# A change to a kernel

A Trainium2 kernel in raw Bass. Each change is traced through the code before it is run; then its result is given, and at the end why.

## The inputs

From the reference program:

~~~python
kernel_name = 'mk_xattn_ffn_d4_seqx_r8_3d7530'
~~~

The reference program's inputs, by name, type and shape:

~~~text
x: float32 [64, 64, 128]
ctx_1024: float32 [64, 64, 128]
L0_xattn_Wq: float32 [128, 128]
L0_xattn_bq: float32 [128]
L0_xattn_Wk: float32 [128, 128]
L0_xattn_bk: float32 [128]
L0_xattn_Wv: float32 [128, 128]
L0_xattn_bv: float32 [128]
L0_xattn_Wo: float32 [128, 128]
L0_xattn_bo: float32 [128]
L0_ffn_router_w: float32 [8, 128]
L0_ffn_expert_w1: float32 [8, 512, 128]
L0_ffn_expert_b1: float32 [8, 512]
L0_ffn_expert_w2: float32 [8, 128, 512]
L0_ffn_expert_b2: float32 [8, 128]
L1_xattn_Wq: float32 [128, 128]
L1_xattn_bq: float32 [128]
L1_xattn_Wk: float32 [128, 128]
L1_xattn_bk: float32 [128]
L1_xattn_Wv: float32 [128, 128]
L1_xattn_bv: float32 [128]
L1_xattn_Wo: float32 [128, 128]
L1_xattn_bo: float32 [128]
L1_ffn_router_w: float32 [16, 128]
L1_ffn_router_b: float32 [16]
L1_ffn_w1: float32 [16, 128, 512]
L1_ffn_b1: float32 [16, 512]
L1_ffn_w2: float32 [16, 512, 128]
L1_ffn_b2: float32 [16, 128]
L2_xattn_igate_w: float32 [8, 384]
L2_xattn_igate_b: float32 [8]
L2_xattn_fgate_w: float32 [8, 384]
L2_xattn_fgate_b: float32 [8]
L2_xattn_out_w: float32 [128]
L2_ffn_Wr: float32 [8, 128]
L2_ffn_W1: float32 [8, 128, 512]
L2_ffn_b1: float32 [8, 512]
L2_ffn_W2: float32 [8, 512, 128]
L2_ffn_b2: float32 [8, 128]
L2_ffn_fw1: float32 [128, 512]
L2_ffn_fb1: float32 [512]
L2_ffn_fw2: float32 [512, 128]
L2_ffn_fb2: float32 [128]
L3_xattn_Wq: float32 [128, 128]
L3_xattn_bq: float32 [128]
L3_xattn_Wk: float32 [128, 128]
L3_xattn_bk: float32 [128]
L3_xattn_Wv: float32 [128, 128]
L3_xattn_bv: float32 [128]
L3_xattn_Wo: float32 [128, 128]
L3_xattn_bo: float32 [128]
L3_ffn_w1: float32 [512, 128]
L3_ffn_conv_w: float32 [512, 1, 3]
L3_ffn_conv_b: float32 [512]
L3_ffn_w2: float32 [128, 512]
~~~

## The kernel

This version passes the check below. Parts that the changes do not touch are left out, as marked.

~~~python
import numpy as np
from contextlib import ExitStack
import concourse.bass as bass
from concourse import mybir
FP32 = mybir.dt.float32
BF16 = mybir.dt.bfloat16
F16 = mybir.dt.float16
I32 = mybir.dt.int32
U32 = mybir.dt.uint32
ALU = mybir.AluOpType
ACT = mybir.ActivationFunctionType
AX = mybir.AxisListType
B, S, C = 64, 64, 128
TOK = B * S
P = 128
TILES = TOK // P
GT = 4
GROUP = GT * P
NG = TILES // GT
PAIRS = GT
LN_EPS = 1e-5
# ... lines 22 to 27 stand in the diff
    def done(self, instruction):
        self.n += 1
# ... lines 30 to 32 left out
    def step(self, instruction):
        self.done(instruction)
        self.sync()
class Kit:
    def __init__(self, nc, A, ctx):
        self.nc, self.A = nc, A
        sb = lambda name, shape, dt=FP32: ctx.enter_context(nc.sbuf_tensor(name, shape, dt))
        self.X = sb("residual", [P, TILES, C])
        self.token = sb("token", [P, TILES])
        self.experts_in = ctx.enter_context(nc.semaphore("experts_in"))
# ... lines 43 to 48 stand in the diff
        self.ones = sb("ones", [P, P])
        self.not_earlier = sb("not_earlier", [P, P])
        self.iota = sb("iota", [P, P])
        self.ones16, self.not_earlier16 = sb("ones16", [P, P], F16), sb("not_earlier16", [P, P], F16)
        self.gate = sb("gate", [P, TOP_K, TILES])
        self.iota_by = sb("iota_by", [P, P, GT * TOP_K], F16)
        self.token_by = sb("token_by", [P, TILES, TOP_K], F16)
        self.slot_back = sb("slot_back", [P, TILES, TOP_K], I32)
    def passed(self, engine):
        engine.sem_inc(self.marks, 1)
def scoped(nc, stack, tag):
    sb = lambda name, shape, dt=FP32: stack.enter_context(nc.sbuf_tensor(f"{tag}_{name}", shape, dt))
    ps = lambda name, shape, dt=FP32: stack.enter_context(nc.psum_tensor(f"{tag}_{name}", shape, dt))
# ... lines 62 to 67 left out
    def sem(name):
        taken.append(nc.alloc_semaphore(name=f"{tag}_{name}"))
        return taken[-1]
# ... lines 71 to 84 left out
class Inputs:
    def __init__(self, kit, sem):
        self.kit, self.ident_in, self.loaded = kit, sem("ident_in"), sem("loaded")
        self.x_in = [sem(f"x_in{g}") for g in range(NG)]
    def load_x(self, sp, groups):
        x = self.kit.A["x"].rearrange("(t p) c -> p t c", p=P)
        for g in groups:
            sp.dma_start(self.kit.X[:, g * GT:(g + 1) * GT, :], x[:, g * GT:(g + 1) * GT, :]).then_inc(self.x_in[g], 16)
    def load_constants(self, sp):
        kit, A = self.kit, self.kit.A
# ... lines 95 to 99 left out
        kit, nc = self.kit, self.kit.nc
# ... lines 101 to 105 left out
class Fetched:
    RING = 2 * GT
    def __init__(self, kit, tag, sb, sem):
        self.kit, self.nc, self.rows_there = kit, kit.nc, MOES[tag].tiles * P
        self.rows = sb("rows", [P, self.RING, TOP_K, C])
        self.halved, self.added = sem("halved"), sem("added")
        self.here = [sem(f"here{i}") for i in range(self.RING)]
    def fetch(self, pool, f):
        slot = f % self.RING
        if f >= self.RING:
            pool.wait_ge(self.added, (f - self.RING) // 2 + 1)
# ... lines 117 to 120 left out
    def add(self, v, pair):
# ... lines 122 to 131 left out
        ins.then_inc(self.added, 1)
def mha(kit, tag, experts=None, ahead=None, ternary=None):
    nc, A = kit.nc, kit.A
    H, DH = 16, C // 16
    HH, HP, VW = H // 2, H // 2, 2 * DH + 2
# ... lines 137 to 152 stand in the diff
        O, OT = [sb(f"O{i}", [P, HP, 2, DH]) for i in range(2)], sb("OT", [C, P])
        ysb = [sb(f"ysb{i}", [P, C]) for i in range(2)]
        p_s = [ps(f"p_s{i}", [P, H * S]) for i in range(2)]
        p_j, p_t, p_o, p_y = (ps(n, [P, 512]) for n in ("p_j", "p_t", "p_o", "p_y"))
# ... lines 157 to 162 stand in the diff
            sem(n) for n in "s_ps mx_ready d_ready t_ps pT_ready o_ps rs_ready o_ready oT_ps oT_ready y_ps y_out y_added".split())
        X = kit.X
        results = Fetched(kit, experts, sb, sem) if experts else None
        inputs = None if experts else Inputs(kit, sem)
# ... lines 167 to 169 left out
        tile = lambda j: 0 <= j < TILES
        group_at = lambda n, lead: (n + lead) // GT if (n + lead) % GT == 0 and 0 <= (n + lead) // GT < NG else None
# ... lines 172 to 185 stand in the diff
        keys_there = lambda g: 16 * (H * (g // 2 + 1) - (0 if g % 2 else BY_POOL))
        @block.sync
        def _(sp):
            column = lambda n: A[f"{tag}_{n}"].rearrange("(c a) -> c a", a=1)
            if inputs:
                inputs.load_x(sp, range(1))
            def context(g):
                s = g % 2
                if g >= 2:
                    sp.wait_ge(v_ps, g - 1)
                sp.dma_start(cT[s][:, :], A["ctxT"][:, g * GROUP:(g + 1) * GROUP]).then_inc(ctx_in[s], 16)
            def keys(g):
# ... lines 198 to 228 stand in the diff
        def _(pool):
            def roots(g):
                pool.wait_ge(var_ready, g + 1)
                if g >= 1:
# ... lines 233 to 239 stand in the diff
            def add_y(j):
                pool.wait_ge(bo_added, j // GT + 1)
                pool.wait_ge(y_out, j + 1)
# ... lines 243 to 249 stand in the diff
                    nc.gpsimd.memset(Km[1][:, :, :], 0.0).then_inc(keys_blank[1], 1)
                for g in due(n, "rooted"):
                    roots(g)
                if inputs and n == -GT:
                    pool.wait_ge(kT_ready, 1)
                    pool.wait_ge(keys_blank[0], 1)
# ... lines 256 to 262 stand in the diff
                if inputs and n == 2 * GT:
                    inputs.lay_out(pool)
# ... lines 265 to 267 left out
        def _(act):
            def copy_y(j):
# ... lines 270 to 272 left out
                nc.scalar.activation(ysb[j % 2][:, :], p_y[:, P:P + C], ACT.Copy).then_inc(y_out, 1)
            def exponential(j, h):
                act.wait_ge(t_ps, 2 * j + h + 1)
                if h == 0 and j >= 1:
                    act.wait_ge(o_ps, j)
                nc.scalar.activation(PT[:, h * 512:(h + 1) * 512], p_t[:, :], ACT.Exp, scale=SCALE).then_inc(pT_ready, 1)
            def turned(j):
# ... lines 280 to 282 left out
                nc.scalar.activation(OT[:, :], p_y[:, 0:P], ACT.Identity, bias=bias["bv"][:, :]).then_inc(oT_ready, 1)
            def keys(g):
                act.wait_ge(k_ps, g + 1)
                if g >= 2:
                    act.wait_ge(keys_in[g % 2], keys_there(g - 2))
                nc.scalar.activation(KT[g % 2][:, :], p_j[:, :], ACT.Identity, bias=bias["bk"][:, :]).then_inc(kT_ready, 1)
            def values(g):
                if g == 0:
                    act.wait_ge(v_blank, 3)
                act.wait_ge(v_ps, g + 1)
                if g >= V_RING:
                    act.wait_ge(o_ps, GT * (g - V_RING) + GT)
                slots = V2[:, g % V_RING * NB:(g % V_RING + 1) * NB].rearrange("p (t e) i c -> p t e i c", e=2)
                for e in range(2):
                    for a in range(2):
                        ins = nc.scalar.activation(slots[a * S:(a + 1) * S, :, e, :, a * DH:(a + 1) * DH],
                                                   p_j[e * S:(e + 1) * S, :].rearrange("p (t i c) -> p t i c", t=GT, c=2 * DH)[:, :, :, a * DH:(a + 1) * DH], ACT.Copy)
                ins.then_inc(v_ready, 1)
            def normalised(g, half):
# ... lines 302 to 307 left out
                if half == 1:
                    ins.then_inc(xn_ready, 1)
            def rows_turned(g):
# ... lines 311 to 313 left out
                nc.scalar.activation(xnT[:, :], (p_j if g else p_t)[:, :], ACT.Copy).then_inc(xnT_ready, 1)
            def queries(g):
                act.wait_ge(q_ps, g + 1)
                if g >= 2:
                    act.wait_ge(s_ps, GT * (g - 2) + GT)
# ... lines 319 to 340 stand in the diff
                for g in due_keys(n):
                    keys(g)
                for g in due(n, "turned"):
# ... lines 344 to 350 stand in the diff
                        normalised(g, half)
        @block.vector
        def _(v):
            po = p_o[:, 0:HP * VW].rearrange("p (i c) -> p i c", c=VW)
# ... lines 355 to 364 left out
            def inverse_sums(j):
                v.wait_ge(o_ps, j + 1)
                nc.vector.reciprocal(rs[:, j % 2, :, :], po[:, :, 2 * DH:VW]).then_inc(rs_ready, 1)
            def weighted(j):
# ... lines 369 to 371 left out
                nc.vector.tensor_tensor(O[j % 2][:, :, :, :], po[:, :, 0:2 * DH].rearrange("p i (a c) -> p i a c", c=DH),
                                        rs[:, j % 2, :, :].unsqueeze(3).to_broadcast([P, HP, 2, DH]), ALU.mult).then_inc(o_ready, 1)
            def statistics(g):
                if inputs:
                    v.wait_ge(inputs.x_in[g], 16)
                else:
                    v.wait_ge(results.added, 2 * g + 2)
# ... lines 379 to 391 left out
            def shifts(g):
                v.wait_ge(rstd_ready, g + 1)
                if g >= 1:
                    v.wait_ge(xn_ready, g)
                nc.vector.scalar_tensor_tensor(shift[:, :], mv[:, :, 0], -1.0, rstd[:, :], ALU.mult, ALU.mult).then_inc(shift_ready, 1)
            def blank_keys(i):
                nc.vector.memset(Km[i][:, :, :], 0.0).then_inc(keys_blank[i], 1)
            if inputs:
# ... lines 400 to 410 stand in the diff
                    inverse_sums(n - 1)
# ... lines 412 to 417 left out
                for g in due(n, "centred"):
                    shifts(g)
                if results:
# ... lines 421 to 430 left out
        def _(pe):
            def scores(j):
                g, t = j // GT, j % GT
                if t == 0:
                    if BY_POOL and g == 0:
                        pe.wait_ge(first_keys_in, 16 * BY_POOL)
                    pe.wait_ge(keys_in[g % 2], keys_there(g))
                    pe.wait_ge(qT_ready, g + 1)
                if j >= 2:
                    pe.wait_ge(d_ready, j - 1)
                for b in range(2):
                    for r in range(2):
                        half = slice(r * S, (r + 1) * S)
                        ins = nc.tensor.matmul(p_s[j % 2][b * S:(b + 1) * S, r * 512:(r + 1) * 512], QT[g % 2][half, t * P + b * S:t * P + (b + 1) * S],
                                               Km[g % 2][half, :, (t * 2 + b) * S:(t * 2 + b + 1) * S], start=True, stop=True)
# ... lines 446 to 452 stand in the diff
                if weights and j + 1 == WEIGH_AT + weights.SUMMED:
                    weights.total(pe, p_o)
                for h in range(2):
                    pe.wait_ge(pT_ready, 2 * j + h + 1)
                    for i in range(4 * h, 4 * h + 4):
                        for b in range(2):
                            ins = nc.tensor.matmul(p_o[b * S:(b + 1) * S, i * VW:(i + 1) * VW], PT[:, i * P + b * S:i * P + (b + 1) * S],
                                                   V2[:, g % V_RING * NB + t * 2 + b, i, :], start=True, stop=True)
                ins.then_inc(o_ps, 1)
            def output(j):
                pe.wait_ge(oT_ready, j + 1)
                nc.tensor.matmul(p_y[:, P:P + C], OT[:, :], W["Wo"][:, :], start=True, stop=True).then_inc(y_ps, 1)
# ... lines 465 to 476 left out
            def keys(g):
# ... lines 478 to 480 left out
                if g >= 2:
                    pe.wait_ge(qT_ready, g)
# ... lines 483 to 489 stand in the diff
                ins.then_inc(v_ps, 1)
# ... lines 491 to 507 stand in the diff
                    weigh(n - 1)
# ... lines 509 to 512 left out
                for g in due(n, "asked"):
                    queries(g)
                if tile(n - 2):
# ... lines 516 to 522 stand in the diff
                if tile(n):
                    turn(n, 1)
class Moe:
    def __init__(self, routed, cap, fallback, gates):
        self.routed, self.cap, self.fallback, self.gates = routed, cap, fallback, gates
        self.experts = routed + fallback
        most = TOK * TOP_K // P + self.experts - 1
        self.tiles = most + most % 2
MOES = {
    "L0_ffn": Moe(8, None, 0, "probs_sum"),
# ... lines 533 to 537 left out
        sb, _, _ = scoped(kit.nc, st, tag + "_w")
        E = MOES[tag].experts
        kit.W1, kit.W2 = sb("w1", [C, E, FF]), sb("w2", [P, E, FK, C])
        kit.B1, kit.B2 = sb("b1", [P, E, FK]), sb("b2", [P, E, C])
        mix()
        moe(kit, tag)
def load_experts(kit, engine, tag, part=0, parts=1):
    A, E = kit.A, MOES[tag].experts
# ... lines 546 to 553 left out
def moe(kit, tag):
    nc = kit.nc
    with ExitStack() as st:
        sb, _, _ = scoped(nc, st, tag)
        r = Route()
        r.top = sb("top", [P, TILES, 8])
        r.values = r.top[:, :, 0:TOP_K]
        r.kept, r.weight, r.spread, r.spill = sb("kept", [P, 2, TILES]), sb("weight", [P, 2, TILES]), sb("spread", [P, TILES, MOES[tag].routed]), sb("spill", [P, TILES])
# ... lines 562 to 567 left out
        r.tile_expert = sb("tile_expert", [1, MOES[tag].tiles], I32)
        route(kit, tag, r)
# ... lines 570 to 575 stand in the diff
    E, R, T, Q = m.experts, m.routed, TILES, GT * TOP_K
    with ExitStack() as st:
        sb, ps, sem = scoped(nc, st, tag + "_r")
# ... lines 579 to 583 left out
        xn, xT = sb("xn", [P, T, C]), [sb(f"xT{i}", [C, GROUP]) for i in range(2)]
# ... lines 585 to 590 left out
        at = [pos, tot]
        sl, far, back, over = sb("sl", [P, 2, T]), sb("far", [P, 2, T]), sb("back", [P, 2, T]), sb("over", [P, T])
# ... lines 593 to 596 left out
        p_x, p_l = [ps(f"p_x{i}", [P, GROUP]) for i in range(2)], [ps(f"p_l{i}", [P, 512]) for i in range(2)]
        p_w, p_not, p_tot, p_rows = (ps(n, [P, 512]) for n in ("p_w", "p_not", "p_tot", "p_rows"))
        weights, wsum_ps, wsum_ready, halves_set, dve, var_ready, rstd_ready, shift_ready, spread, offset_ready = (
            sem(n) for n in "weights wsum_ps wsum_ready halves_set dve var_ready rstd_ready shift_ready spread offset_ready".split())
        xn_ready, xT_ps, xT_ready, logits_ps, lg_read, lg_ready, topped, kept, blank = (
            sem(n) for n in "xn_ready xT_ps xT_ready logits_ps lg_read lg_ready topped kept blank".split())
# ... lines 603 to 608 stand in the diff
        ROUNDS = 1 if not m.fallback else E
        ALL_TOPPED = 2 * NG + 1
        part = lambda q: slice(q * PART, (q + 1) * PART)
        group = lambda t, n: t[:, n * GT:(n + 1) * GT, :].rearrange("p t k -> p (t k)")
        @block.sync
# ... lines 614 to 623 stand in the diff
            nc.gpsimd.memset(half_powers[:, :], -0.5).then_inc(halves_set, 1)
            pool.wait_ge(halves_set, 1)
            for q in range(PARTS):
# ... lines 627 to 633 left out
                tt(offset[:, part(q), :], shift[:, part(q)].unsqueeze(2).to_broadcast(some), wsum[:, :].unsqueeze(1).to_broadcast(some), ALU.mult).then_inc(spread, 1)
                pool.wait_ge(spread, q + 1)
                tt(offset[:, part(q), :], offset[:, part(q), :], br[:, :].unsqueeze(1).to_broadcast(some), ALU.add).then_inc(offset_ready, 1)
            nc.gpsimd.memset(restart[:, :, 1:T], 1.0).then_inc(blank, 1)
            nc.gpsimd.memset(restart[:, :, 0:1], 0.0).then_inc(blank, 1)
            nc.gpsimd.memset(ones_e[:, :], 1.0).then_inc(blank, 1)
# ... lines 640 to 645 stand in the diff
            for k in range(TOP_K):
                tt(r.weight[:, k, :], r.values[:, :, k], top, ALU.subtract).then_inc(exps, 1)
        @block.scalar
        def _(act):
            for g in range(NG + 3):
                if g == 1:
                    act.wait_ge(wsum_ps, 1)
                    nc.scalar.activation(wsum[:, :], p_w[:, 0:R], ACT.Copy).then_inc(wsum_ready, 1)
                if g < NG:
# ... lines 655 to 657 left out
                    nc.scalar.activation(xT[g % 2][:, :], p_x[g % 2][:, :], ACT.Copy).then_inc(xT_ready, 1)
                if g >= 3:
                    act.wait_ge(shift_ready, (g - 3) * GT // PART + 1)
                    for t in range((g - 3) * GT, (g - 2) * GT):
                        ins = nc.scalar.activation(xn[:, t, :], X[:, t, :], ACT.Identity, bias=shift[:, t:t + 1], scale=rstd[:, t:t + 1])
                    ins.then_inc(xn_ready, 1)
# ... lines 664 to 669 stand in the diff
            for g in range(NG + 1):
                if g == 1:
                    pe.wait_ge(weights, 32)
                    nc.tensor.matmul(p_w[:, 0:R], kit.ones[:, :], wr[:, :], start=True, stop=True).then_inc(wsum_ps, 1)
                if g < NG:
                    if g >= 2:
                        pe.wait_ge(xT_ready, g - 1)
                    for j in range(GT):
                        ins = nc.tensor.transpose(p_x[g % 2][:, j * P:(j + 1) * P], X[:, g * GT + j, :], ident[:, :])
                    ins.then_inc(xT_ps, 1)
                if g >= 1:
                    t = (g - 1) % 2
                    pe.wait_ge(xT_ready, g)
                    if g >= 3:
                        pe.wait_ge(lg_read, g - 2)
                    for j in range(GT):
                        ins = nc.tensor.matmul(p_l[t][:, j * R:(j + 1) * R], xT[t][:, j * P:(j + 1) * P], wr[:, :], start=True, stop=True)
                    ins.then_inc(logits_ps, 1)
            for n in range(ROUNDS):
                pe.wait_ge(asked, n + 1)
                src = both[:, n, :] if m.fallback else both[:, :, :]
# ... lines 691 to 696 stand in the diff
                for q in range(Q):
                    ins = nc.tensor.matmul(p_rows[:, 0:m.tiles], at_row[n % 2][:, :, q], token_at[n % 2][:, :, q],
                                           start=(n == 0 and q == 0), stop=(n == NG - 1 and q == Q - 1))
# ... lines 700 to 703 left out
        def _(v):
# ... lines 705 to 800 left out
            slots, homes = sl, sl
            if m.fallback:
                slots = far
# ... lines 804 to 864 left out
def run_experts(kit, tag, r):
    nc, m = kit.nc, MOES[tag]
    T, D = m.tiles, 4
    with ExitStack() as st:
        sb, ps, sem = scoped(nc, st, tag + "_e")
# ... lines 870 to 872 left out
        p_x, p_h, p_y = ([ps(f"{n}{i}", [P, 512]) for i in range(2)] for n in ("p_x", "p_h", "p_y"))
        in_done, out_done = [sem(f"in_done{i}") for i in range(D)], [sem(f"out_done{i}") for i in range(D)]
        x_ps, xT_ready, w1_ready, h_ps, hb_ready, g_ready, y_ps, y_ready = (
# ... lines 876 to 980 left out
class Results:
    def __init__(self, kit, tag, sb, sem):
        self.kit, self.nc, self.rows_there = kit, kit.nc, MOES[tag].tiles * P
        self.rows, self.where = ([sb(f"{n}{i}", shape, dt) for i in range(2)] for n, shape, dt in (
            ("rows", [P, GT, TOP_K, C], FP32), ("where", [P, GT, TOP_K], I32)))
        self.staged, self.halved, self.added = sem("staged"), sem("halved"), sem("added")
        self.here = [[sem(f"here{i}{j}") for j in range(GT)] for i in range(2)]
# ... lines 988 to 1016 left out
def attention(kit, tag, experts, ahead):
    nc, A = kit.nc, kit.A
    SCALE = C ** -0.5
    NB = GROUP // S
    with ExitStack() as st:
        sb, ps, sem = scoped(nc, st, tag)
        w = {n: sb(n, [C, C]) for n in ("Wq", "Wk", "Wv", "Wo")}
        bias = {n: sb(n, [C, 1]) for n in ("bq", "bk", "bv")}
        bo = sb("bo", [P, C])
        cT = [sb(f"cT{i}", [C, GROUP]) for i in range(2)]
# ... lines 1027 to 1029 left out
        QT, KT, V = ([sb(f"{n}{i}", shape) for i in range(2)] for n, shape in (("QT", [C, GROUP]), ("KT", [C, GROUP]), ("V", [S, NB * C])))
        Pm, mx, su, rs = sb("Pm", [P, PAIRS, S]), sb("mx", [P, PAIRS]), sb("su", [P, PAIRS]), sb("rs", [P, PAIRS])
        PT, aT = sb("PT", [S, GROUP]), sb("aT", [C, GROUP])
        p_x, p_q, p_k, p_st, p_a, p_y = (ps(n, [P, 512]) for n in ("p_x", "p_q", "p_k", "p_st", "p_a", "p_y"))
        p_v = ps("p_v", [P, 1024])
        kv_in, rest_in, dve, var_ready, std_ready, rstd_ready = (sem(n) for n in ("kv_in", "rest_in", "dve", "var_ready", "std_ready", "rstd_ready"))
# ... lines 1036 to 1041 left out
        results = Results(kit, experts, sb, sem)
# ... lines 1043 to 1151 left out
                    nc.vector.scalar_tensor_tensor(aT[:, :], p_a[:, :], bias["bv"][:, :], xnT[:, group(m)], ALU.add, ALU.add).then_inc(a_ready, 1)
# ... lines 1153 to 1189 left out
                    nc.tensor.matmul(p_k[:, :], w["Wk"][:, :], cT[s][:, :], start=True, stop=True).then_inc(k_ps, 1)
# ... lines 1191 to 1194 left out
                        ins = nc.tensor.matmul(p_v[0:S, b * C:(b + 1) * C], cT[s][:, b * S:(b + 1) * S], w["Wv"][:, :], start=True, stop=True)
# ... lines 1196 to 1219 left out
                        ins = nc.tensor.matmul(p_y[:, j * C:(j + 1) * C], aT[:, j * P:(j + 1) * P], w["Wo"][:, :], start=False, stop=(j == GT - 1),
                                               skip_group_check=True)
# ... lines 1222 to 1232 left out
                    nc.tensor.matmul(p_q[:, :], w["Wq"][:, :], xnT[:, group(n + 1)], start=True, stop=True).then_inc(q_ps, 1)
            run(pe, step)
def mlstm(kit, tag, experts, ahead):
    nc, A = kit.nc, kit.A
    H, DH = 8, 16
    HH, HP = H // 2, H // 2
    VW = 2 * DH + 2
    NB = GROUP // S
    EPS = 1e-6
    FAR = 1e30
    HALVES, CHUNKS = 2, 8
    CHUNK = 2 * P
    ROWS = H * CHUNKS
# ... lines 1246 to 1248 left out
    with ExitStack() as st:
        sb, ps, sem = scoped(nc, st, tag)
# ... lines 1251 to 1256 left out
        QT, V2 = sb("QT", [C, TOK]), sb("V2", [P, B, HP, VW])
        left, en = [sb(f"left{i}", [P, GROUP]) for i in range(2)], sb("en", [P, HALVES, 2, H, CHUNKS])
        cT, c2 = [sb(f"cT{i}", [C, GROUP]) for i in range(2)], [sb(f"c2_{i}", [P, NB, C]) for i in range(2)]
# ... lines 1260 to 1264 left out
        Km, right = [sb(f"Km{i}", [C, NB, HH, S]) for i in range(2)], [sb(f"right{i}", [P, NB, HH, S]) for i in range(2)]
# ... lines 1266 to 1270 left out
        p_x, p_g, p_t, p_o = (ps(n, [P, 512]) for n in ("p_x", "p_g", "p_t", "p_o"))
        p_d, p_q = ps("p_d", [P, 1024]), ps("p_q", [P, 1024])
        spread_g = nc.dram_tensor(f"{tag}_spread_g", (HALVES, H, 2 * CHUNKS, 2, HH, S), FP32, kind="Internal").ap()
        rows_m = nc.dram_tensor(f"{tag}_rows_m", (HALVES, H, CHUNKS * CHUNK), FP32, kind="Internal").ap()
        consts_in, zeroed, blank, set_up = sem("consts_in"), sem("zeroed"), sem("blank"), sem("set_up")
        ctxT_in, ctx_in = [sem(f"ctxT_in{i}") for i in range(2)], [sem(f"ctx_in{i}") for i in range(2)]
        keys_in, right_in = [sem(f"keys_in{i}") for i in range(2)], [sem(f"right_in{i}") for i in range(2)]
        stored = sem("stored")
        dve, var_ready, std_ready, shift_ready, xn_ready, xT_ps, qT_ready, v_made, g_ps, kv_done = (
# ... lines 1280 to 1282 left out
        d_ps, s_ps, e_ready, c_ready, t_ps, cT_ready, o_ps, sums_ready, normed, cen_ready, sq_ready, hv_ready, root_ready, hr_ready, scaled, halves_set, last_scaled, y_added = (
            sem(n) for n in "d_ps s_ps e_ready c_ready t_ps cT_ready o_ps sums_ready normed cen_ready sq_ready hv_ready root_ready hr_ready scaled halves_set last_scaled y_added".split())
        X = kit.X
        results = Fetched(kit, experts, sb, sem)
# ... lines 1287 to 1292 left out
        def _(sp):
# ... lines 1294 to 1298 left out
            def context(g):
                s = g % 2
                if g >= 2:
                    sp.wait_ge(kv_done, g - 1)
                sp.dma_start(cT[s][:, :], A["ctxT"][:, g * GROUP:(g + 1) * GROUP]).then_inc(ctxT_in[s], 16)
                if g >= 2:
                    sp.wait_ge(v_made, g - 1)
                for twice in range(2):
                    sp.dma_start(c2[s][twice * S:(twice + 1) * S, :, :],
                                 A["ctx"][g * GROUP:(g + 1) * GROUP, :].rearrange("(b s) c -> s b c", s=S)).then_inc(ctx_in[s], 16)
# ... lines 1309 to 1324 left out
            def store(f):
                if f == 0:
                    sp.wait_ge(blank, 16 * HALVES)
                sp.wait_ge(chained, CHAIN * f + 3)
                for h in range(H):
                    at = f * ROWS + h * CHUNKS
                    sp.dma_start(spread_g[f, h, :, :, h % HH, :].rearrange("(c u) b t -> c (u b) t", u=2),
                                 minus_g[at:at + CHUNKS, :].rearrange("c (q t) -> c q t", t=S)).then_inc(stored, 16)
                sp.wait_ge(chained, CHAIN * f + 4)
                sp.dma_start(rows_m[f].rearrange("h (c x) -> (h c) x", x=CHUNK), minus_m[rows(f), :]).then_inc(stored, 16)
                sp.wait_ge(stored, 16 * (H + 1) * (f + 1))
# ... lines 1336 to 1374 left out
        def _(act):
# ... lines 1376 to 1430 left out
            def turned(j):
# ... lines 1432 to 1461 left out
        def _(v):
# ... lines 1463 to 1540 left out
            def normalise(k):
                f = k // CHUNKS
                at = 0
                def own(ins):
# ... lines 1545 to 1560 left out
            def spread(k):
# ... lines 1562 to 1607 left out
        def _(pe):
# ... lines 1609 to 1643 left out
            def scores(j):
# ... lines 1645 to 1650 left out
                at = lambda p, b, r: p[b * S:(b + 1) * S, r * 512:r * 512 + HH * S]
# ... lines 1652 to 1667 left out
            def values(j):
                u = j % 2
                pe.wait_ge(cT_ready, j + 1)
                if u == 0 and j >= 2:
                    if j == 2:
                        pe.wait_ge(fi_ready, 2 * HALVES)
                    if j >= 4:
                        pe.wait_ge(normed, NORM * (j // 2 - 2) + 3)
                for i in range(HP):
                    for b in range(2):
                        ins = nc.tensor.matmul(outs(j // 2)[b * S:(b + 1) * S, (u * HP + i) * VW:(u * HP + i + 1) * VW],
                                               CT[u][:, i * P + b * S:i * P + (b + 1) * S], V2[:, 2 * j + b, i, :], start=True, stop=True)
                ins.then_inc(o_ps, 1)
# ... lines 1681 to 1700 left out
class TernaryWeights:
    STEPS, SUMMED, SPLIT = 15, 3, 7
    def __init__(self, kit, tag, q, sb, sem):
        self.kit, self.tag, self.q = kit, tag, q
        self.w1, self.w2, self.taps = sb("t_w1", [C, FF]), sb("t_w2", [P, FK, C]), sb("t_taps", [P, q.TAPS, FF])
        self.wsum, self.wscale, self.wq = sb("t_wsum", [P, 2]), sb("t_wscale", [P, 2]), sb("t_wq", [P, FF])
        self.conv_b, self.part_rows = sb("t_conv_b", [P, FF]), sb("t_part_rows", [P, P])
        self.rest = [self.conv_b, sb("t_rest1", [P, FF]), sb("t_rest2", [P, FF])]
        self.part = [sb(f"t_part{i}", [P, FF], BF16) for i in range(3)]
        self.loaded, self.set_up, self.w_ps, self.mean_ready, self.split, self.placed = (sem(f"t_{n}") for n in "loaded set_up w_ps mean_ready split placed".split())
    def load(self, engine):
        A, tag = self.kit.A, self.tag
        engine.dma_start(self.w1[:, :], A[f"{tag}_w1"]).then_inc(self.loaded, 16)
        engine.dma_start(self.w2[:, :, :], A[f"{tag}_w2"]).then_inc(self.loaded, 16)
        for k in range(self.q.TAPS):
            engine.dma_start(self.taps[:, k, :], A[f"{tag}_conv_w"][k:k + 1, :].to_broadcast([P, FF])).then_inc(self.loaded, 16)
        engine.dma_start(self.conv_b[:, :], A[f"{tag}_conv_b"].rearrange("(a c) -> a c", a=1).to_broadcast([P, FF])).then_inc(self.loaded, 16)
        engine.dma_start(self.part_rows[:, :], A["part_rows"]).then_inc(self.loaded, 16)
# ... lines 1719 to 1733 left out
        elif n in (4, 8):
            m = 1 if n == 4 else 0
            ins = ts(wq[:, :], both[m], self.wscale[:, m:m + 1], q.ROUND, ALU.mult, ALU.add)
        elif n in (5, 9):
            ins = ts(wq[:, :], wq[:, :], q.ROUND, None, ALU.subtract)
        elif n in (6, 10):
# ... lines 1740 to 1774 left out
class Quantised:
    TAPS = 3
    ROUND = 1.5 * 2.0 ** 23
    def __init__(self, sb):
        self.w1t, self.w2q = sb("w1t", [C, self.TAPS, FF]), sb("w2q", [P, FK, C], BF16)
        self.wmean, self.identb = sb("wmean", [P, 2]), sb("identb", [P, P], BF16)
        self.bias_parts, self.bias_rows = sb("bias_parts", [P, FF], BF16), sb("bias_rows", [P, P], BF16)
def last_layer(kit, attn, ffn, experts, out):
    with ExitStack() as st:
        sb, _, _ = scoped(kit.nc, st, ffn)
        q = Quantised(sb)
        mha(kit, attn, experts, ternary=(ffn, q))
        quantised_ffn(kit, ffn, q, out)
def quantised_ffn(kit, tag, q, out):
    nc, A = kit.nc, kit.A
    TAPS, ROUND = q.TAPS, q.ROUND
    with ExitStack() as st:
        sb, ps, sem = scoped(nc, st, tag + "_m")
# ... lines 1793 to 1802 left out
        p_x = [ps(f"p_x{i}", [P, 512]) for i in range(2)]
# ... lines 1804 to 1806 left out
        set_up, dve, max_ready, stored = (sem(n) for n in "set_up dve max_ready stored".split())
        sums, var_ready, rstd_ready, shift_ready, xn_ready, scale_ready, rounded, xq_ready, xT_ps, xT_ready = (
            sem(n) for n in "sums var_ready rstd_ready shift_ready xn_ready scale_ready rounded xq_ready xT_ps xT_ready".split())
        h_ps, s_ready, scaled, hq_ready, hT_ps, hT_ready, y_ps, y_added = (
            sem(n) for n in "h_ps s_ready scaled hq_ready hT_ps hT_ready y_ps y_added".split())
# ... lines 1812 to 1815 left out
        def group_at(n, lead):
            return (n + lead) // GT if (n + lead) % GT == 0 and 0 <= n + lead < TILES else None
# ... lines 1818 to 1992 left out
def build(nc, A, out, phases=range(4)):
    with ExitStack() as ctx:
        kit = Kit(nc, A, ctx)
# ... lines 1996 to 2020 left out
    bias = lambda b: np.ascontiguousarray(b.reshape(-1, FK, P).transpose(2, 0, 1))
# ... lines 2022 to 2053 left out
def kernel(**inputs):
# ... lines 2055 to 2057 left out
    arrays, A = {}, {}
    for name, a in arrays_for(inputs).items():
        arrays[f"in_{name}_dram"] = a
        A[name] = nc.dram_tensor(f"in_{name}_dram", a.shape, mybir.dt.from_np(a.dtype), kind="ExternalInput").ap()
# ... lines 2062 to 2065 left out
~~~

## The check

Each version is built for the chip and then run in the instruction-level simulator with its race detector on. The run must end, and the outputs must be finite and agree with the reference within bounds. A version can fail by a data race, a semaphore race, a deadlock, NaN or inf, wrong values, a read of memory that it has not written, or a refusal by the build. The simulator fills memory that was never written with NaN and refuses most reads of bytes that still belong to an earlier tile.

## Change 1, to the kernel above

~~~diff
--- before.py
+++ after.py
@@ -22,6 +22,10 @@
 FF = 512
 FK = FF // P
 TOP_K = 2
+LAST = "L3_xattn"
+LAST_HEADS, LAST_DH = 16, C // 16
+LAST_WIDTH = 2 * LAST_DH + 2
+MADE_IN = {"L0_ffn": (0, 1), "L1_ffn": (2, 3, 4), "L2_ffn": (5, 6, 7)}
 class Chain:
     def __init__(self, engine, sem):
         self.engine, self.sem, self.n = engine, sem, 0
@@ -43,6 +47,8 @@
         self.experts_loaded = 0
         self.normed = nc.dram_tensor("normed_rows", (TOK, C), FP32, kind="Internal").ap()
         self.expert_out = nc.dram_tensor("expert_rows", (max(m.tiles for m in MOES.values()) * P, C), FP32, kind="Internal").ap()
+        self.keys_far = nc.dram_tensor("last_keys", (NG, C, GROUP), FP32, kind="Internal").ap()
+        self.values_far = nc.dram_tensor("last_values", (NG, P, GROUP // S * LAST_HEADS // 2 * LAST_WIDTH), FP32, kind="Internal").ap()
         self.marks = ctx.enter_context(nc.semaphore("marks"))
         self.minus_half = sb("minus_half", [P, GT])
         self.ident = sb("identity", [P, P])
@@ -137,16 +143,18 @@
     NB, V_RING, PARTS = GROUP // S, 3, 4
     SCALE = DH ** -0.5
     FETCH = 13
-    FIRST, LAST = -FETCH, TILES + 3
+    FIRST, END = -FETCH, TILES + 3
     with ExitStack() as st:
         sb, ps, sem = scoped(nc, st, tag)
-        W = {n: sb(n, [C, C]) for n in ("Wq", "Wk", "Wv", "Wo")}
-        bias = {n: sb(n, [C, 1]) for n in ("bq", "bk", "bv")}
+        far = tag == LAST
+        W = {n: sb(n, [C, C]) for n in ("Wq", "Wo") + (() if far else ("Wk", "Wv"))}
+        bias = {n: sb(n, [C, 1]) for n in ("bq", "bv") + (() if far else ("bk",))}
         bo = sb("bo", [P, C])
-        cT = [sb(f"cT{i}", [C, GROUP]) for i in range(2)]
+        cT = [] if far else [sb(f"cT{i}", [C, GROUP]) for i in range(2)]
+        REST = 16 * (len(W) + len(bias) + 1 - (0 if far else 2))
         stats, mv, var, rstd, shift = sb("stats", [P, GT, 6]), sb("mv", [P, GT, 2]), sb("var", [P, GT]), sb("rstd", [P, GT]), sb("shift", [P, GT])
         xn, xnT = sb("xn", [P, GT, C]), sb("xnT", [C, GROUP])
-        QT, KT = [sb(f"QT{i}", [C, GROUP]) for i in range(2)], [sb(f"KT{i}", [C, GROUP]) for i in range(2)]
+        QT, KT = [sb(f"QT{i}", [C, GROUP]) for i in range(2)], [] if far else [sb(f"KT{i}", [C, GROUP]) for i in range(2)]
         Km, V2 = [sb(f"Km{i}", [C, HH, GROUP]) for i in range(2)], sb("V2", [P, V_RING * NB, HP, VW])
         D, PT = [sb(f"D{i}", [P, H * S]) for i in range(2)], sb("PT", [P, H * S])
         mx, rs = sb("mx", [P, 2, H]), sb("rs", [P, 2, HP, 2])
@@ -157,6 +165,7 @@
         k_in, rest_in, v_blank = sem("k_in"), sem("rest_in"), sem("v_blank")
         keys_blank, first_keys_in = [sem(f"keys_blank{i}") for i in range(2)], sem("first_keys_in")
         ctx_in, keys_in = [sem(f"ctx_in{i}") for i in range(2)], [sem(f"keys_in{i}") for i in range(2)]
+        values_in = [sem(f"values_in{i}") for i in range(V_RING if far else 0)]
         dve, var_ready, rstd_ready, shift_ready, xn_ready, xT_ps, xnT_ready, q_ps, qT_ready, k_ps, kT_ready, v_ps, v_ready, bo_added = (
             sem(n) for n in "dve var_ready rstd_ready shift_ready xn_ready xT_ps xnT_ready q_ps qT_ready k_ps kT_ready v_ps v_ready bo_added".split())
         s_ps, mx_ready, d_ready, t_ps, pT_ready, o_ps, rs_ready, o_ready, oT_ps, oT_ready, y_ps, y_out, y_added = (
@@ -172,14 +181,15 @@
         def rows_at(g):
             at = GT * g
             if g == 0:
-                return dict(added=(-10, -9), spread=-8, rooted=GT - FETCH, centred=-6, scaled=(-5, -5), turned=-4, asked=-3)
+                return dict(added=(-10, -9), spread=-8, rooted=-8 if results else -9, centred=-6, scaled=(-5, -5), turned=-4, asked=-3)
             if results and g == 1:
-                return dict(added=(-2, -1), spread=-1, rooted=-2, centred=0, scaled=(0, 0), turned=at - 3, asked=at - 2)
+                return dict(added=(-2, -1), spread=-1, rooted=-4, centred=0, scaled=(0, 0), turned=at - 3, asked=at - 2)
             if results and g == 2:
                 return dict(added=(0, 1), spread=1, rooted=1, centred=2, scaled=(2, 3), turned=at - 3, asked=at - 2)
             return dict(added=(at - 10, at - 9), spread=at - 8, rooted=at - 7, centred=at - 6, scaled=(at - 6, at - 5), turned=at - 3, asked=at - 2)
         keys_at = lambda g: -2 if g == 1 else GT * g - 5
-        due_keys = lambda n: [g for g in range(NG) if keys_at(g) == n]
+        due_keys = lambda n: [g for g in range(NG) if keys_at(g) == n and not far]
+        due_values = lambda n: [g for g in range(NG) if GT * g - 4 == n and not far]
         due = lambda n, what: [g for g in range(NG) if rows_at(g)[what] == n]
         due_half = lambda n, what, i: [g for g in range(NG) if rows_at(g)[what][i] == n]
         BY_POOL = 5 if inputs else 0
@@ -198,31 +208,44 @@
                 s = g % 2
                 if g < 2:
                     sp.wait_ge(keys_blank[g], 1)
-                sp.wait_ge(kT_ready, g + 1)
+                if not far:
+                    sp.wait_ge(kT_ready, g + 1)
                 if g >= 2:
                     sp.wait_ge(s_ps, GT * (g - 2) + GT)
                 for h in range(BY_POOL if g == 0 else 0, H):
                     own = slice(h * DH, (h + 1) * DH)
-                    sp.dma_start(Km[s][own, h % HH, :], KT[s][own, :]).then_inc(keys_in[s], 16)
-            context(0)
-            sp.dma_start(W["Wk"][:, :], A[f"{tag}_Wk"]).then_inc(k_in, 16)
-            sp.dma_start(bias["bk"][:, :], column("bk")).then_inc(k_in, 16)
-            if inputs:
-                inputs.load_x(sp, range(1, 2))
-            context(1)
+                    sp.dma_start(Km[s][own, h % HH, :], kit.keys_far[g, own, :] if far else KT[s][own, :]).then_inc(keys_in[s], 16)
+            def values(g):
+                if g == 1:
+                    sp.wait_ge(xn_ready, 1)
+                if g >= V_RING:
+                    sp.wait_ge(o_ps, GT * (g - V_RING) + GT)
+                slots = V2[:, g % V_RING * NB:(g % V_RING + 1) * NB].rearrange("p b i c -> p (b i c)")
+                sp.dma_start(slots, kit.values_far[g]).then_inc(values_in[g % V_RING], 16)
+            if not far:
+                context(0)
+                sp.dma_start(W["Wk"][:, :], A[f"{tag}_Wk"]).then_inc(k_in, 16)
+                sp.dma_start(bias["bk"][:, :], column("bk")).then_inc(k_in, 16)
+                if inputs:
+                    inputs.load_x(sp, range(1, 2))
+                context(1)
             if inputs:
                 inputs.load_x(sp, range(2, 3))
             for g in range(NG):
+                if far and g >= 2:
+                    values(g)
                 keys(g)
+                if far and g < 2:
+                    values(g)
                 if inputs and g == 0:
                     inputs.load_x(sp, range(3, NG))
-                if g + 2 < NG:
+                if g + 2 < NG and not far:
                     context(g + 2)
                 if inputs and g == 1:
                     inputs.load_constants(sp)
                 if ahead and 2 <= g < 2 + PARTS:
                     load_experts(kit, sp, ahead, g - 2, PARTS)
-            sp.wait_ge(rest_in, 16 * 6)
+            sp.wait_ge(rest_in, REST)
             if weights:
                 weights.place_bias(sp)
         @block.gpsimd
@@ -233,7 +256,7 @@
                     pool.wait_ge(xn_ready, g)
                 nc.gpsimd.tensor_tensor(rstd[:, :], var[:, :], kit.minus_half[:, :], ALU.pow).then_inc(rstd_ready, 1)
             def add_bias(g):
-                pool.wait_ge(rest_in, 16 * 6)
+                pool.wait_ge(rest_in, REST)
                 pool.wait_ge(xn_ready, g + 1)
                 x = X[:, g * GT:(g + 1) * GT, :]
                 nc.gpsimd.tensor_tensor(x, x, bo[:, :].unsqueeze(1).to_broadcast([P, GT, C]), ALU.add).then_inc(bo_added, 1)
@@ -243,7 +266,7 @@
                 nc.gpsimd.tensor_tensor(X[:, j, :], X[:, j, :], ysb[j % 2][:, :], ALU.add).then_inc(y_added, 1)
             if inputs:
                 nc.gpsimd.memset(Km[0][:, :, :], 0.0).then_inc(keys_blank[0], 1)
-            for n in range(FIRST, LAST):
+            for n in range(FIRST, END):
                 if results and tile(n + FETCH):
                     results.fetch(pool, n + FETCH)
                 if inputs and n == 1 - GT:
@@ -256,7 +279,7 @@
                     for h in range(BY_POOL):
                         own = slice(h * DH, (h + 1) * DH)
                         pool.dma_start(Km[0][own, h % HH, :], KT[0][own, :]).then_inc(first_keys_in, 16)
-                if (g := group_at(n, 3)) is not None:
+                if (g := group_at(n, 1 if results else 3)) is not None:
                     add_bias(g)
                 if tile(n - 3):
                     add_y(n - 3)
@@ -319,22 +342,23 @@
                 nc.scalar.activation(QT[g % 2][:, :], (p_j if g else p_o)[:, :], ACT.Identity, bias=bias["bq"][:, :]).then_inc(qT_ready, 1)
             if inputs:
                 act.dma_start(kit.ident[:, :], A["ident"]).then_inc(inputs.ident_in, 16)
-            for n in ("Wv", "Wq", "Wo"):
+            for n in ("Wq", "Wo") if far else ("Wv", "Wq", "Wo"):
                 act.dma_start(W[n][:, :], A[f"{tag}_{n}"]).then_inc(rest_in, 16)
             for n in ("bq", "bv"):
                 act.dma_start(bias[n][:, :], A[f"{tag}_{n}"].rearrange("(c a) -> c a", a=1)).then_inc(rest_in, 16)
             act.dma_start(bo[:, :], A[f"{tag}_bo"].rearrange("(a c) -> a c", a=1).to_broadcast([P, C])).then_inc(rest_in, 16)
             if weights:
                 weights.load(act)
-            act.wait_ge(k_in, 16 * 2)
-            for n in range(FIRST, LAST):
+            if not far:
+                act.wait_ge(k_in, 16 * 2)
+            for n in range(FIRST, END):
                 if tile(n - 3):
                     copy_y(n - 3)
                 if tile(n):
                     exponential(n, 0)
                 for g in due(n, "asked"):
                     if g == 0:
-                        act.wait_ge(rest_in, 16 * 6)
+                        act.wait_ge(rest_in, REST)
                     queries(g)
                 if tile(n - 2):
                     turned(n - 2)
@@ -344,7 +368,7 @@
                     rows_turned(g)
                 if tile(n):
                     exponential(n, 1)
-                if (g := group_at(n, 4)) is not None:
+                for g in due_values(n):
                     values(g)
                 for half in range(2):
                     for g in due_half(n, "scaled", half):
@@ -400,11 +424,12 @@
                 nc.vector.memset(kit.minus_half[:, :], -0.5)
             else:
                 blank_keys(0)
-            nc.vector.memset(V2[:, :, :, :], 0.0).then_inc(v_blank, 1)
-            v.wait_ge(v_blank, 1)
-            nc.vector.memset(V2[0:S, :, :, 2 * DH:2 * DH + 1], 1.0).then_inc(v_blank, 1)
-            nc.vector.memset(V2[S:P, :, :, 2 * DH + 1:VW], 1.0).then_inc(v_blank, 1)
-            for n in range(FIRST, LAST):
+            if not far:
+                nc.vector.memset(V2[:, :, :, :], 0.0).then_inc(v_blank, 1)
+                v.wait_ge(v_blank, 1)
+                nc.vector.memset(V2[0:S, :, :, 2 * DH:2 * DH + 1], 1.0).then_inc(v_blank, 1)
+                nc.vector.memset(V2[S:P, :, :, 2 * DH + 1:VW], 1.0).then_inc(v_blank, 1)
+            for n in range(FIRST, END):
                 if tile(n + 1):
                     largest(n + 1)
                 if tile(n - 1):
@@ -446,7 +471,9 @@
                 ins.then_inc(s_ps, 1)
             def weigh(j):
                 g, t = j // GT, j % GT
-                if t == 0:
+                if t == 0 and far:
+                    pe.wait_ge(values_in[g % V_RING], 16 * (g // V_RING + 1))
+                elif t == 0:
                     pe.wait_ge(v_ready, g + 1)
                 if j >= 1:
                     pe.wait_ge(o_ready, j)
@@ -483,7 +510,7 @@
                 nc.tensor.matmul(p_j[:, :], W["Wk"][:, :], cT[g % 2][:, :], start=True, stop=True).then_inc(k_ps, 1)
             def values(g):
                 if g == 0:
-                    pe.wait_ge(rest_in, 16 * 6)
+                    pe.wait_ge(rest_in, REST)
                 pe.wait_ge(kT_ready, g + 1)
                 for t in range(GT):
                     ins = nc.tensor.matmul(p_j[:, t * C:(t + 1) * C], cT[g % 2][:, t * P:(t + 1) * P], W["Wv"][:, :], start=True, stop=True)
@@ -491,17 +518,22 @@
             def turn_rows(g):
                 if g == 0 and inputs:
                     pe.wait_ge(inputs.ident_in, 16)
-                if g >= 1:
+                if far and g >= 2:
+                    pe.wait_ge(qT_ready, g)
+                elif g >= 1 and not far:
                     pe.wait_ge(v_ready, g + 1)
                 pe.wait_ge(xn_ready, g + 1)
                 for j in range(GT):
                     ins = nc.tensor.transpose((p_j if g else p_t)[:, j * P:(j + 1) * P], xn[:, j, :], kit.ident[:, :])
                 ins.then_inc(xT_ps, 1)
             def queries(g):
+                if far and g == 0:
+                    pe.wait_ge(rest_in, REST)
                 pe.wait_ge(xnT_ready, g + 1)
                 nc.tensor.matmul((p_j if g else p_o)[:, :], W["Wq"][:, :], xnT[:, :], start=True, stop=True).then_inc(q_ps, 1)
-            pe.wait_ge(k_in, 16 * 2)
-            for n in range(FIRST, LAST):
+            if not far:
+                pe.wait_ge(k_in, 16 * 2)
+            for n in range(FIRST, END):
                 if tile(n + 1):
                     scores(n + 1)
                 if tile(n - 1):
@@ -516,7 +548,7 @@
                     turn_back(n - 2)
                 for g in due_keys(n):
                     keys(g)
-                if (g := group_at(n, 4)) is not None:
+                for g in due_values(n):
                     values(g)
                 for g in due(n, "turned"):
                     turn_rows(g)
@@ -570,6 +602,76 @@
         run_experts(kit, tag, r)
 class Route:
     pass
+class LastKeys:
+    def __init__(self, kit, tag, sb, sem, banks_k, banks_v):
+        self.kit, self.nc, self.groups = kit, kit.nc, MADE_IN[tag]
+        self.p_k, self.p_v = banks_k, banks_v
+        self.Wk, self.Wv, self.bk = sb("Wk", [C, C]), sb("Wv", [C, C]), sb("bk", [C, 1])
+        self.cT = [sb(f"cT{i}", [C, GROUP]) for i in range(len(self.groups))]
+        self.KT = [sb(f"KT{i}", [C, GROUP]) for i in range(2)]
+        self.V2 = [sb(f"V2_{i}", [P, GROUP // S, LAST_HEADS // 2, LAST_WIDTH]) for i in range(2)]
+        self.kv_in, self.v_blank, self.k_ps, self.v_ps, self.k_made, self.v_made = (
+            sem(n) for n in "kv_in v_blank k_ps v_ps k_made v_made".split())
+        self.k_out, self.v_out = ([sem(f"{n}{i}") for i in range(2)] for n in ("k_out", "v_out"))
+    def load(self, sp):
+        A = self.kit.A
+        sp.dma_start(self.Wk[:, :], A[f"{LAST}_Wk"]).then_inc(self.kv_in, 16)
+        sp.dma_start(self.Wv[:, :], A[f"{LAST}_Wv"]).then_inc(self.kv_in, 16)
+        sp.dma_start(self.bk[:, :], A[f"{LAST}_bk"].rearrange("(c a) -> c a", a=1)).then_inc(self.kv_in, 16)
+        for i, g in enumerate(self.groups):
+            sp.dma_start(self.cT[i][:, :], A["ctxT"][:, g * GROUP:(g + 1) * GROUP]).then_inc(self.kv_in, 16)
+    def blank(self, pool):
+        memset, done = self.nc.gpsimd.memset, self.v_blank
+        for V2 in self.V2:
+            memset(V2[:, :, :, :], 0.0).then_inc(done, 1)
+        pool.wait_ge(done, 2)
+        for V2 in self.V2:
+            memset(V2[0:S, :, :, 2 * LAST_DH:2 * LAST_DH + 1], 1.0).then_inc(done, 1)
+        pool.wait_ge(done, 4)
+        for V2 in self.V2:
+            memset(V2[S:P, :, :, 2 * LAST_DH + 1:LAST_WIDTH], 1.0).then_inc(done, 1)
+        pool.wait_ge(done, 6)
+    def products(self, pe, i):
+        nc = self.nc
+        if i == 0:
+            pe.wait_ge(self.kv_in, 16 * (3 + len(self.groups)))
+        if i >= 2:
+            pe.wait_ge(self.k_made, i - 1)
+        nc.tensor.matmul(self.p_k[i % 2][:, :], self.Wk[:, :], self.cT[i][:, :], start=True, stop=True).then_inc(self.k_ps, 1)
+        if i >= 2:
+            pe.wait_ge(self.v_made, i - 1)
+        for t in range(GT):
+            ins = nc.tensor.matmul(self.p_v[i % 2][:, t * C:(t + 1) * C], self.cT[i][:, t * P:(t + 1) * P], self.Wv[:, :], start=True, stop=True)
+        ins.then_inc(self.v_ps, 1)
+    def copies(self, act, i):
+        nc, b = self.nc, i % 2
+        act.wait_ge(self.k_ps, i + 1)
+        if i >= 2:
+            act.wait_ge(self.k_out[b], 16 * (i // 2))
+        nc.scalar.activation(self.KT[b][:, :], self.p_k[b][:, :], ACT.Identity, bias=self.bk[:, :]).then_inc(self.k_made, 1)
+        if i == 0:
+            act.wait_ge(self.v_blank, 6)
+        act.wait_ge(self.v_ps, i + 1)
+        if i >= 2:
+            act.wait_ge(self.v_out[b], 16 * (i // 2))
+        slots = self.V2[b][:, :, :, :].rearrange("p (t e) i c -> p t e i c", e=2)
+        for e in range(2):
+            for a in range(2):
+                one = slice(a * LAST_DH, (a + 1) * LAST_DH)
+                ins = nc.scalar.activation(slots[a * S:(a + 1) * S, :, e, :, one],
+                                           self.p_v[b][e * S:(e + 1) * S, :].rearrange("p (t i c) -> p t i c", t=GT, c=2 * LAST_DH)[:, :, :, one], ACT.Copy)
+        ins.then_inc(self.v_made, 1)
+    def store(self, sp, i):
+        b, g = i % 2, self.groups[i]
+        sp.wait_ge(self.k_made, i + 1)
+        sp.dma_start(self.kit.keys_far[g], self.KT[b][:, :]).then_inc(self.k_out[b], 16)
+        sp.wait_ge(self.v_made, i + 1)
+        sp.dma_start(self.kit.values_far[g], self.V2[b][:, :, :, :].rearrange("p b i c -> p (b i c)")).then_inc(self.v_out[b], 16)
+    def stored(self, sp):
+        for b in range(2):
+            count = len(range(b, len(self.groups), 2))
+            sp.wait_ge(self.k_out[b], 16 * count)
+            sp.wait_ge(self.v_out[b], 16 * count)
 NOWHERE = 1 << 20
 def route(kit, tag, r):
     nc, A, m = kit.nc, kit.A, MOES[tag]
@@ -603,6 +705,8 @@
         asked, totalled, counted, exps, rows_ready, matched, tokens_ready, summed, listed, te_ready, te_ps = (
             sem(n) for n in "asked totalled counted exps rows_ready matched tokens_ready summed listed te_ready te_ps".split())
         X = kit.X
+        last_keys = LastKeys(kit, tag, sb, sem, p_x, p_l)
+        made = range(len(last_keys.groups))
         block = st.enter_context(nc.Block())
         PART = 2 * GT
         PARTS = T // PART
@@ -614,10 +718,14 @@
         def _(sp):
             sp.dma_start(wr[:, :], A[f"{tag}_router_w"]).then_inc(weights, 16)
             sp.dma_start(br[:, :], A[f"{tag}_router_b"].rearrange("(a c) -> a c", a=1).to_broadcast([P, R])).then_inc(weights, 16)
+            last_keys.load(sp)
             for g in range(NG):
                 sp.wait_ge(xn_ready, g + 1)
                 sp.dma_start(kit.normed[g * GROUP:(g + 1) * GROUP, :].rearrange("(t p) c -> p t c", p=P), xn[:, g * GT:(g + 1) * GT, :]).then_inc(kept, 16)
+            for i in made:
+                last_keys.store(sp, i)
             sp.wait_ge(kept, 16 * NG)
+            last_keys.stored(sp)
         @block.gpsimd
         def _(pool):
             tt = nc.gpsimd.tensor_tensor
@@ -640,6 +748,7 @@
             nc.gpsimd.memset(r.open[:, :], 1.0).then_inc(blank, 1)
             for k in range(TOP_K):
                 nc.gpsimd.memset(M[k][:, R - 1 + m.fallback:E, :], 0.0).then_inc(blank, 1)
+            last_keys.blank(pool)
             top = r.values[:, :, 0]
             pool.wait_ge(topped, ALL_TOPPED)
             tt(r.spread[:, :, :], r.logits[:, :, :], top.unsqueeze(2).to_broadcast([P, T, R]), ALU.subtract).then_inc(exps, 1)
@@ -664,6 +773,8 @@
             act.wait_ge(exps, 3)
             nc.scalar.activation(r.spread[:, :, :], r.spread[:, :, :], ACT.Exp)
             nc.scalar.activation(r.weight[:, :, :], r.weight[:, :, :], ACT.Exp).then_inc(exps, 1)
+            for i in made:
+                last_keys.copies(act, i)
             act.wait_ge(exps, 4)
         @block.tensor
         def _(pe):
@@ -691,6 +802,10 @@
                 width = T if m.fallback else E * T
                 nc.tensor.matmul(p_tot[:, 0:width], kit.ones16[:, :], src, start=True, stop=True).then_inc(totalled, 1)
                 nc.tensor.matmul(p_not[:, 0:width], kit.not_earlier16[:, :], src, start=True, stop=True).then_inc(counted, 1)
+            pe.wait_ge(xT_ready, NG)
+            pe.wait_ge(lg_read, NG)
+            for i in made:
+                last_keys.products(pe, i)
             for n in range(NG):
                 pe.wait_ge(rows_ready, n + 1)
                 pe.wait_ge(tokens_ready, n + 1)
~~~

### Trace

1. Hunks in order.
 - Constants: `LAST`, `LAST_HEADS`, `LAST_DH`, `LAST_WIDTH`, `MADE_IN`.
 - Kit: DRAM `keys_far`, `values_far`.
 - mha setup: `LAST` becomes `END`; `far` drops `Wk`, `Wv`, `bk`, `cT`, `KT`; `REST` replaces 16*6; semaphores `values_in`.
 - mha schedule: `rooted` for g=0 and g=1, `due_keys`, `due_values`.
 - SP: far `keys` reads DRAM, new `values(g)` fills V2.
 - Pool: `REST`, `END`, `add_bias` lead 1 with results.
 - ACT: fewer weight loads, no `k_in` wait if far.
 - DVE: no V2 blanking if far.
 - PE: `weigh`, `turn_rows`, `queries` waits.
 - `LastKeys`: two weights, a bias, 2 or 3 `cT`, two `KT`, two `V2`, ten semaphores, banks `p_x`, `p_l`.
 - route: calls on SP, Pool, ACT, PE.

2. Shapes. C=128, so `LAST_DH`=8 and `LAST_WIDTH`=18, equal to DH=8 and VW=2*8+2=18 in mha. The width of `values_far` is 8*16//2*18 = 1152. One V2 ring slot is NB*HP*VW = 8*8*18 = 1152. `keys_far[g, own, :]` is 8 rows by 512, as is `Km[s][own, h % HH, :]`. NG=8, and `MADE_IN` lists 0 to 7 once each. Every group is produced and the shapes agree.

3. `REST`. Not far: 4+3+1-2 = 6, so 96, the old constant. Far: 2+2+1 = 5, so 80; ACT issues Wq, Wo, bq, bv, bo, five DMAs. Each wait is for the full sum, as the Trainium skill's DMA page demands. PE used to reach this wait through `values(0)`; the far path now has `if far and g == 0: pe.wait_ge(rest_in, REST)` before Wq is read. ACT waits again before `queries(0)`.

4. Is a removed wait missed on `p_j`? Far transposes put g=0 in `p_t` and g≥1 in `p_j`; queries use `p_o`, then `p_j`. g=1 is the first use of `p_j`. For g=2, `pe.wait_ge(qT_ready, 2)` means ACT has evacuated queries(1). g=7 waits for 7. Query g writes `p_j` only after `xnT_ready` g+1, the transpose's evacuation. `p_t` and `p_o` of g=0 are drained before scores(0), which waits `qT_ready` 1. `xnT` is rewritten after ACT's own `queries(g-1)`, which waited `q_ps` g. No overlap.

5. V2 ring in far. SP order is keys0, values0, keys1, values1, values2, keys2, values3, keys3 and so on. values(3) waits `o_ps` 4, so slot 0's readers weigh(0..3) are done. weigh(12) waits `values_in[0]` ≥ 32; the DMAs on it are g=0, 3, 6. The second is issued only after weigh(0) passed 16, so increments cannot mix. values(7) waits `o_ps` 20, on slot 1, last read by g=4. Could SP stall scores? scores(12) needs keys(3), behind values(3), needing only weigh(3), which PE issues long before. values(1) waits `xn_ready` 1, which needs neither keys nor values. No cycle.

6. Km in far. keys(0) waits `keys_blank[0]`, given by `blank_keys(0)`. The blanking of Km[1] with results lies in DVE lines left out; the diff does not change it. keys(2) waits `s_ps` 4. `keys_there` with BY_POOL=0 gives 256 for g=0 and 1, as 16 heads do.

7. Pool order with results. roots(0) moves to n=-8, waiting `var_ready` 1, which follows added pairs 0 and 1 from fetches 0..3, issued by n=-10. roots(1) moves from -2 to -4. Does Pool then block something DVE needs to reach `spread` at -1? Pairs 2 and 3 need fetches 4..7, issued at n=-9..-6. fetch(8) and fetch(9) need `added` 1 only. DVE at n=-1 may first wait for scores(0); that chain is queries(0), xnT, xn, shift(0), roots(0), already past. `add_bias(0)` moves to n=-1, and only `add_y`, Pool's own from n=3, is printed waiting on it. The last is `add_bias(7)` at n=27, before `add_y(28)` at 31. `xn_ready` g+1 guards X; scaled(1) at n=0 precedes `add_bias(1)` at n=3. The movement closes.

8. The `LAST` name. Module `LAST` is a string; the printed mha loops now use `END`, and no local assignment to `LAST` remains in that function's printed text. The call that passes the tag to `last_layer` is left out.

9. `LastKeys` on PE. Before products, `pe.wait_ge(xT_ready, NG)` frees `p_x` and `pe.wait_ge(lg_read, NG)` frees `p_l`. The PE loop's own wait `lg_read` g-2 shows one count per group. Product 0 writes banks `p_x[0]`, `p_l[0]`; product 1 the others; product 2 waits `k_made` 1 and `v_made` 1. `v_made` sits on the last of ACT's four in-order copies, so the bank is no longer read. `kv_in` waits 16*5 or 16*6, matching 3+2 or 3+3 loads. ACT reads `bk` with no wait of its own, but `k_ps` comes from a matmul issued after PE waited the whole of `kv_in`, which includes `bk`. Ordered. Whether the left-out tile-expert matmul writes `p_x` or `p_l` cannot be seen.

10. Deadlock through ACT? copies(0) stands after `exps` 3, given by Pool after `topped`, and `last_keys.blank` waits only on itself before that. `topped` rests on logits issued by PE earlier. ACT's fourth `exps` increment comes before copies. copies(2) waits `k_out[0]` 16 and `v_out[0]` 16, from SP store(0), which waits `k_made` 1 and `v_made` 1. SP first needs `xn_ready` 8, which ACT gives in its earlier loop. No cycle.

11. V2 contents. Pool zeroes both buffers (count 2), sets column 16 on rows 0..63 (4), column 17 on rows 64..127 (6). Each stage is waited for. ACT waits 6, then writes columns 0..7 on the upper half and 8..15 on the lower. The off-diagonal parts stay zero and the ones stay, so the stored 1152 columns are fully written and equal the old layout.

12. Stores. Copy 2 rewrites KT[0] only after `k_out[0]` 16; store(2) brings 32. `stored` waits 32/16 for three groups and 16/16 for two, so DRAM is complete and the buffers may be freed. The far read happens in a later block.

13. Space. The largest addition is 1024 + 4 + 6144 + 4096 + 9216, about 20 KB per partition in route, while mha far shrinks. The total cannot be formed because sizes are left out. PSUM gains no bank.

14. Weighing. No printed line gives a fault. The riskiest access is the reuse of `p_x` and `p_l` by `products`, closed by the waits on `xT_ready` NG and `lg_read` NG and by `k_made`/`v_made`. Remaining doubt lies in unseen lines: route's total space and the bank of the last small matmul. The forecast is that the version passes.

Verdict before the run: it passes the check (chance of passing: 85 in 100).

### Result

The version passed the check. It also gave the right result on a Trainium2 chip.

## Why change 1 passed

A near version failed with a data race:

~~~text
RaceCondition: Single-core race (core 0)
READ(L3_xattn_Wq) without proper synchronization with prior op WRITE(L3_xattn_Wq) that updates L3_xattn_rest_in to 16, but this READ only waited on L3_xattn_rest_in >= 0 since its last clear or decrement (1099 increments before that are not counted). The prior op is SDMA packets on HWDGE queue of Activation (qActDynamicHW) engines 0,1,2,3,4,5,6,7,8,9,10,11,12,13,14,15 (#21 on engine 0).
[cut]
~~~

From that version to this one:

~~~diff
--- before.py
+++ after.py
@@ -528,4 +528,6 @@
                 ins.then_inc(xT_ps, 1)
             def queries(g):
+                if far and g == 0:
+                    pe.wait_ge(rest_in, REST)
                 pe.wait_ge(xnT_ready, g + 1)
                 nc.tensor.matmul((p_j if g else p_o)[:, :], W["Wq"][:, :], xnT[:, :], start=True, stop=True).then_inc(q_ps, 1)
~~~

In the far block the wait that protected `Wq` goes away with the code around it. Before the change, PE ran `values(0)` at n = -4. Its `pe.wait_ge(rest_in, 16 * 6)` came before `queries(0)` at n = -3, which reads `W["Wq"]`. With `due_values` empty for `far`, PE never calls `values`, and its `k_in` wait is gone too. `xnT_ready` orders only the moving operand. ACT's own `rest_in` wait precedes its evacuation of the product, so it comes too late for PE's read.

The near version shows this: READ of `L3_xattn_Wq` against the DMA write that updates `L3_xattn_rest_in` to 16, with the reader having waited only for >= 0. Wq is the first DMA that ACT issues on `rest_in` there. The only lines that differ are `if far and g == 0: pe.wait_ge(rest_in, REST)`. `REST` is 16 * (2 + 2 + 1) = 80, the full sum of five DMAs. The Trainium skill's DMA page says that only the full count shows that the data has landed. Blocks that are not far still run `values(0)` first, where `REST` is 96.

The version passed the simulator and also gave the right result on the chip. The near version on a chip: not run.

The trace in hindsight. The forecast was right. Step 3 decided it: it found that PE had reached the `rest_in` wait through `values(0)`, recounted `REST` as 80 against 96, and closed `Wq` with the new line in `queries`. Step 14 named the reuse of `p_x` and `p_l` as riskiest, while the near version broke at `Wq`. Steps 6, 8, 9 and 13 left points to lines not printed: the blanking of `Km[1]`, the caller's tag, the bank of the last small matmul, and total space. The pass settles that these do not fail the check in this version.

To carry over. When a variant skips a routine on one engine, list the semaphore waits inside it and check that each later read on that engine, here PE's first read of `Wq`, still has a wait for the full DMA count before it.
